# Gated cross-attention block with expert feed-forward and quantised output projection

A Trainium2 kernel in raw Bass, and a series of changes to it. Each change is traced through the code, then its result is given.

The kernel handles one batch element per trip of a loop that the four compute engines run `B` times; the sync engine runs `B - 1` trips and issues the last store after its loop. Each trip does a masked multi-head attention, a top-two expert feed-forward, a second attention and a rounded projection, joined by the gated sums `x1`, `x2`, `x3` and `x4`. The tensor engine fills the eight banks of `ps`, the scalar and vector engines read them into on-chip buffers, and the gpsimd engine supplies the reciprocal deviations of the layer norms. All order between engines comes from semaphores that are never reset: `at(name, i, k)` gives the count due after `i` whole trips plus `k` posts of the current one, with `PER` holding the posts of a trip. The `stored` semaphore starts at 1 and gains 16 for each store of `x4`, so the vector engine asks for `i * 16 + 1` before it rewrites that buffer.

## The inputs

The reference program's inputs, by name, type and shape:

~~~text
x: float32 [4, 512, 128]
ctx_1024: float32 [4, 154, 128]
mask_BxSxS2_ik1: int32 [4, 512, 154]
g_xattn: float32 [2]
g_ffn: float32 [2]
L0_xattn_Wq: float32 [16, 128, 8]
L0_xattn_Wk: float32 [16, 128, 8]
L0_xattn_Wv: float32 [16, 128, 8]
L0_xattn_Wu: float32 [128, 128]
L0_xattn_bu: float32 [128]
L0_ffn_Wg: float32 [128, 8]
L0_ffn_W1: float32 [8, 128, 256]
L0_ffn_W2: float32 [8, 256, 128]
L1_xattn_Wq: float32 [128, 128]
L1_xattn_bq: float32 [128]
L1_xattn_Wk: float32 [128, 128]
L1_xattn_bk: float32 [128]
L1_xattn_Wv: float32 [128, 128]
L1_xattn_bv: float32 [128]
L1_xattn_Wr: float32 [128, 128]
L1_xattn_br: float32 [128]
L1_ffn_kernel: bfloat16 [128, 128]
L1_ffn_input_scale: float32 [1]
L1_ffn_kernel_scale: float32 [1]
L1_ffn_bias: bfloat16 [128]
~~~

## The kernel

This version passes the check below. Parts that the changes do not touch are left out, as marked.

~~~python
from contextlib import ExitStack
import concourse.bass as bass
from concourse import mybir
P = 128
ALU = mybir.AluOpType
ACT = mybir.ActivationFunctionType
X = mybir.AxisListType.X
F32 = mybir.dt.float32
BF16 = mybir.dt.bfloat16
F16 = mybir.dt.float16
I32 = mybir.dt.int32
U32 = mybir.dt.uint32
H, DK = 16, 8
HG = 4
NG = H // HG
ROWS = P // HG
MROW = 3 * DK
E_N, F_N = 8, 256
FC = E_N * F_N // P
WS = 64.0
MASKED = -1.0e30
EPS = 1e-5
TWO_PI = 6.283185307179586
TWO_PI_HI = 6.28125
TWO_PI_LO = TWO_PI - TWO_PI_HI
PI = 3.1415925
ROUND = 12582912.0
W_COLS = {}
# ... lines 29 to 34 left out
W_TOTAL = _at
W_EARLY = W_COLS["wg"][0]
C_COLS = {"ident": (0, 128), "lo_q": (128, 129), "lo_k": (129, 130), "one": (130, 131), "iota": (131, 139)}
C_TOTAL = 139
def flamingo_gated(nc, x, ctx_t, mask, wts, w1, w2, kern, kbias, consts, out):
    B, S, D = x.shape
    T = ctx_t.shape[2]
    ST = S // P
    T0 = P
    TR = T - T0
    TH = T // 2
# ... lines 46 to 49 left out
    with ExitStack() as stack:
        def sb(name, shape, dt):
            return stack.enter_context(nc.sbuf_tensor(name, shape, dt))
        def sem(name):
            return stack.enter_context(nc.semaphore(name))
# ... lines 55 to 76 left out
        eps = sb("eps", [P, ST], F32)
        carrier = sb("carrier", [P, 1], F32)
        khat = sb("khat", [P, B, T], F32)
        ctx_all = sb("ctx_all", [P, B, T], F32)
# ... lines 81 to 84 left out
        def w(name):
            a, b = W_COLS[name]
            return w_sb[:, a:b]
        def cst(name):
            a, b = C_COLS[name]
            return c_sb[:, a:b]
# ... lines 91 to 161 left out
        ps = stack.enter_context(nc.psum_tensor("ps", [P, 8, 512], F32))
        def bank(n):
            return ps[:, n, :]
        def bank16(n, dt):
            return ps[:, n, :].bitcast(dt)
# ... lines 167 to 172 left out
        attn_w_set, ffn_w_set, dve_setup = map(sem, ["attn_w_set", "ffn_w_set", "dve_setup"])
        x_loaded, ctx_loaded, mask_loaded, stored = map(sem, ["x_loaded", "ctx_loaded", "mask_loaded", "stored"])
        dve_step, pool_step = sem("dve_step"), sem("pool_step")
        DVE_STEPS, POOL_STEPS = 34, 4
        PER = {
            "ctx_rem_ready": 1, "mask_zero": 1, "bias_ready": 1, "bias_tr": 1, "bias_t_ready": 1,
            "k_mm": 1, "k_hi_ready": 1, "k_ready": 1, "v_mm": 1, "v_ready": 1,
            "var_ready": 4, "rstd_ready": 4, "xn_ready": 4, "xn_tr": 3, "xn_t_ready": 2,
            "q_mm": NG, "q_hi_ready": NG, "q_ready": NG,
            "max_mm": NG * ST, "max_done": NG * ST, "max_tr": NG, "q_shifted": NG,
            "score_mm": NG * (HG + 1), "probs_ready": NG * (HG + 1), "av_mm": NG, "av_ready": NG,
            "av_tr": NG, "att_ready": NG, "att_tr": 1, "att_t_ready": 1, "y0_mm": 1,
            "y0_read": 1, "x1_ready": 1, "xhi_ready": 1, "xlo_ready": 1, "gate_mm": 1,
            "gate_read": 1, "gap_ready": 1, "e_gap_ready": 1, "comb_ready": 1, "comb_tr": 1,
            "comb_t_ready": 1, "cbc_mm": E_N, "up_mm": FC, "h_ready": FC, "hc_ready": FC,
            "down_mm": FC, "ffn_t_ready": 1, "ffn_tr": 1, "x2_ready": 1, "q1_mm": 1,
            "q1_ready": 1, "s1_mm": 1, "nmax1_ready": 1, "p1_ready": ST, "p1_tr": 1,
            "p1a_ready": 1, "p1b_ready": 1, "o1_mm": 1, "x3_ready": 1, "xq_ready": 1,
            "xq_tr": 1, "xq_t_ready": 1, "y1_mm": 1, "y1_ready": 1, "x4_ready": 1,
        }
        SEM = {name: sem(name) for name in PER}
        def at(name, i, k=None):
            return i * PER[name] + (PER[name] if k is None else k)
        def alone(eng):
            eng.wait_ge(consts_in, 16)
        block = stack.enter_context(nc.Block())
        @block.sync
        def _(sp):
            sp.dma_start(x_in[:, :, :], x_v[0, :, :, :]).then_inc(x_loaded, 16)
            sp.dma_start(c_sb[:, :], consts[:, :]).then_inc(consts_in, 16)
            sp.dma_start(w_sb[:, 0:W_EARLY], wts[:, 0:W_EARLY]).then_inc(early_in, 16)
            sp.dma_start(ctx_sb[:, :], ctx_t[0, :, :]).then_inc(ctx_loaded, 16)
            sp.dma_start(mask_sb[:, :, :], mask_v[0, :, :, :]).then_inc(mask_loaded, 16)
            sp.dma_start(w_sb[:, W_EARLY:W_TOTAL], wts[:, W_EARLY:W_TOTAL]).then_inc(late_in, 16)
            sp.dma_start(ctx_all[:, :, :], ctx_t.rearrange("b d t -> d b t")).then_inc(ctx_all_in, 16)
            sp.dma_start(kern_sb[:, :], kern[:, :]).then_inc(kern_in, 16)
            sp.dma_start(kbias_sb[:, :], kbias[:, :]).then_inc(kern_in, 16)
            sp.dma_start(w1_sb[:, :], w1[:, :]).then_inc(w1_in, 16)
            sp.dma_start(w2_sb[:, :, :], w2.rearrange("p (c d) -> p c d", d=D)).then_inc(w2_in, 16)
            sp.sem_inc(stored, 1)
            with sp.Fori(0, B - 1) as i:
                sp.wait_ge(SEM["v_mm"], at("v_mm", i))
                sp.wait_ge(SEM["ctx_rem_ready"], at("ctx_rem_ready", i))
                sp.dma_start(ctx_sb[:, :], ctx_t[bass.ds(i + 1, 1), :, :].rearrange("a d t -> (a d) t")
                             ).then_inc(ctx_loaded, 16)
                sp.wait_ge(SEM["mask_zero"], at("mask_zero", i))
                sp.dma_start(mask_sb[:, :, :],
                             mask_v[bass.ds(i + 1, 1), :, :, :].rearrange("a p s t -> (a p) s t")
                             ).then_inc(mask_loaded, 16)
                sp.wait_ge(SEM["x1_ready"], at("x1_ready", i))
                sp.dma_start(x_in[:, :, :],
                             x_v[bass.ds(i + 1, 1), :, :, :].rearrange("a p s d -> (a p) s d")
                             ).then_inc(x_loaded, 16)
                sp.wait_ge(SEM["x4_ready"], at("x4_ready", i))
                sp.dma_start(out_v[bass.ds(i, 1), :, :, :].rearrange("a p s d -> (a p) s d"), x4[:, :, :]
                             ).then_inc(stored, 16)
            sp.wait_ge(SEM["x4_ready"], at("x4_ready", B - 1))
            sp.dma_start(out_v[B - 1, :, :, :], x4[:, :, :]).then_inc(stored, 16)
            sp.wait_ge(stored, 16 * B + 1)
        @block.gpsimd
        def _(pool):
            for t in (kdiag, krem, vaug, vrem, neg_max, comb, ctx_rem, wq_rep, wk_rep):
                nc.gpsimd.memset(t[:], 0.0).then_inc(zeros_set, 1)
            nc.gpsimd.memset(bias_rem[:], MASKED).then_inc(zeros_set, 1)
            nc.gpsimd.memset(half_neg[:], -0.5).then_inc(zeros_set, 1)
            nc.gpsimd.memset(eps[:], EPS).then_inc(zeros_set, 1)
            pool.wait_ge(zeros_set, 12)
            nc.gpsimd.memset(vaug[:, :, DK:DK + 1], 1.0).then_inc(ones_set, 1)
            for j in range(HG):
                pool.wait_ge(ones_set, j + 1)
                nc.gpsimd.memset(vrem[ROWS * j:ROWS * j + ROWS, :, j, DK:DK + 1], 1.0).then_inc(ones_set, 1)
            with pool.Fori(0, B) as i:
                steps = [0]
                def settled(ins):
                    steps[0] += 1
                    ins.then_inc(pool_step, 1)
                    pool.wait_ge(pool_step, i * POOL_STEPS + steps[0])
                for n in range(4):
                    pool.wait_ge(SEM["var_ready"], at("var_ready", i, n + 1))
                    settled(nc.gpsimd.tensor_tensor(var_e[:, :], mv[:, :, 1], eps[:, :], ALU.add))
                    nc.gpsimd.tensor_tensor(rstd[:, :], var_e[:, :], half_neg[:, :], ALU.pow
                                            ).then_inc(SEM["rstd_ready"], 1)
                assert steps[0] == POOL_STEPS
        @block.scalar
        def _(act):
            act.wait_ge(early_in, 16)
# ... lines 259 to 266 left out
            with act.Fori(0, B) as i:
# ... lines 268 to 281 left out
                def av_copy(g):
                    act.wait_ge(SEM["av_mm"], at("av_mm", i, g + 1))
                    if g >= 2:
                        act.wait_ge(SEM["av_tr"], at("av_tr", i, g - 1))
                    nc.scalar.activation(av_t[:, g % 2, :], bank(6), ACT.Copy).then_inc(SEM["av_ready"], 1)
                for g in range(NG):
                    for j in range(HG + 1):
                        n = (HG + 1) * g + j
                        act.wait_ge(SEM["score_mm"], at("score_mm", i, n + 1))
                        if g >= 2 and j == 0:
                            act.wait_ge(SEM["av_mm"], at("av_mm", i, g - 1))
# ... lines 293 to 321 left out
                for s in range(ST):
                    nc.scalar.activation(p1[:, s, :], s1_ps[:, s, :], ACT.Exp, bias=nmax1[:, s:s + 1],
                                         accum_out=sum1[:, s:s + 1]).then_inc(SEM["p1_ready"], 1)
                act.wait_ge(SEM["p1_tr"], at("p1_tr", i))
                nc.scalar.activation(p1_t[0:TH, 0, :], ps[0:TH, 4, :], ACT.Copy).then_inc(SEM["p1a_ready"], 1)
                act.wait_ge(SEM["xq_tr"], at("xq_tr", i))
                nc.scalar.activation(xq_t[:, :], bank16(7, BF16)[:, 0:S], ACT.Copy
                                     ).then_inc(SEM["xq_t_ready"], 1)
                act.wait_ge(SEM["y1_mm"], at("y1_mm", i))
                nc.scalar.activation(y_s[:, :, :].rearrange("p s d -> p (s d)"), bank(6), ACT.Copy,
                                     scale=s_prod[:, 0:1]).then_inc(SEM["y1_ready"], 1)
        @block.vector
        def _(dve):
            setup = [0]
            def set_up(ins):
                setup[0] += 1
                ins.then_inc(dve_setup, 1)
                dve.wait_ge(dve_setup, setup[0])
            def round_e4m3(step, v, n, dst):
                step(nc.vector.tensor_scalar(fe[:, 0:n], v.bitcast(I32), 0x7F800000, None, ALU.bitwise_and))
                step(nc.vector.tensor_scalar(fc[:, 0:n], fe[:, 0:n].bitcast(F32), 2.0 ** -6, 1.5 * 2.0 ** 20,
                                             ALU.max, ALU.mult))
                step(nc.vector.tensor_tensor(fw[:, 0:n], v, fc[:, 0:n], ALU.add))
                step(nc.vector.tensor_tensor(fq[:, 0:n], fw[:, 0:n], fc[:, 0:n], ALU.subtract))
                step(nc.vector.tensor_tensor(fo[:, 0:n], fq[:, 0:n], fq[:, 0:n], ALU.mult))
                step(nc.vector.tensor_scalar(fn[:, 0:n], fo[:, 0:n], 448.0 ** 2, 3.0e38, ALU.is_gt, ALU.mult))
                step(nc.vector.tensor_scalar(fo[:, 0:n], fn[:, 0:n], 3.0e38, 0.0, ALU.mult, ALU.mult))
                return nc.vector.tensor_tensor(dst, fo[:, 0:n], fq[:, 0:n], ALU.add)
# ... lines 350 to 376 left out
                                           ps[:, 2:4, 0:2 * T], w("br1"), None, ALU.add))
            set_up(nc.vector.tensor_scalar(zf, zf, TWO_PI / 4, None, ALU.add))
            set_up(nc.vector.tensor_scalar(nf, zf, 1.0 / TWO_PI, ROUND, ALU.mult, ALU.add))
            set_up(nc.vector.tensor_scalar(nf, nf, ROUND, None, ALU.subtract))
            set_up(nc.vector.scalar_tensor_tensor(out=rf, in0=nf, scalar=-TWO_PI_HI, in1=zf,
                                                  op0=ALU.mult, op1=ALU.add))
            set_up(nc.vector.scalar_tensor_tensor(out=zf, in0=nf, scalar=-TWO_PI_LO, in1=rf,
                                                  op0=ALU.mult, op1=ALU.add))
            nc.vector.tensor_scalar(rf, zf, PI, -PI, ALU.min, ALU.max).then_inc(z_reduced, 1)
            dve.wait_ge(w1_in, 16)
            w1_hf = w1_hi[:, :, :].rearrange("p c f -> p (c f)")
            w1_lf = w1_lo[:, :, :].rearrange("p c f -> p (c f)")
            set_up(nc.vector.tensor_scalar(w1_s[:, :], w1_sb[:, :], WS, None, ALU.mult))
            set_up(nc.vector.tensor_copy(w1_hf, w1_s[:, :]))
            nc.vector.tensor_tensor(w1_lf, w1_s[:, :], w1_hf, ALU.subtract).then_inc(ffn_w_set, 1)
            dve.wait_ge(gates_set, 1)
            dve.wait_ge(ones_set, HG + 1)
            with dve.Fori(0, B) as i:
                steps = [0]
                def settled(ins):
                    steps[0] += 1
                    ins.then_inc(dve_step, 1)
                    dve.wait_ge(dve_step, i * DVE_STEPS + steps[0])
                def layer_norm(n, src, dst):
                    for s in range(ST):
                        last = nc.vector.bn_stats(stats[:, s, :], src[:, s, :])
                    settled(last)
                    nc.vector.memset(carrier[:, :], 0.0)
                    for s in range(ST):
                        last = nc.vector.bn_aggr(mv[:, s, :], stats[:, s, :])
                    last.then_inc(SEM["var_ready"], 1)
                    dve.wait_ge(SEM["rstd_ready"], at("rstd_ready", i, n + 1))
                    by = rstd
                    if n == 0:
                        settled(nc.vector.tensor_tensor(rstd_q[:, :], rstd[:, :], keep[:, :], ALU.mult))
                        by = rstd_q
                    for s in range(ST):
                        last = nc.vector.tensor_scalar(dst[:, s, :], src[:, s, :], mv[:, s, 0:1],
                                                       by[:, s:s + 1], ALU.subtract, ALU.mult)
                    last.then_inc(SEM["xn_ready"], 1)
                dve.wait_ge(ctx_loaded, i * 16 + 16)
                nc.vector.tensor_copy(ctx_rem[:, :, 0:TR],
                                      ctx_sb[:, T0:T].unsqueeze(1).broadcast_to([P, HG, TR])
                                      ).then_inc(SEM["ctx_rem_ready"], 1)
                dve.wait_ge(mask_loaded, i * 16 + 16)
                nc.vector.tensor_scalar(is_zero[:, :, :], mask_sb[:, :, :], 0.0, None, ALU.is_equal
                                        ).then_inc(SEM["mask_zero"], 1)
                dve.wait_ge(SEM["mask_zero"], at("mask_zero", i))
                settled(nc.vector.tensor_reduce(all_zero[:, :], is_zero[:, :, :], X, ALU.min))
                settled(nc.vector.tensor_scalar(keep[:, :], all_zero[:, :], -1.0, 1.0, ALU.mult, ALU.add))
                settled(nc.vector.tensor_scalar(fill[:, :], keep[:, :], MASKED, None, ALU.mult))
                nc.vector.tensor_tensor(bias_st[:, :, :], is_zero[:, :, :],
                                        fill[:, :].unsqueeze(2).broadcast_to([P, ST, T]), ALU.mult)
                for j in range(HG):
                    last = nc.vector.tensor_tensor(bias_rem[:, :, j, 0:TR], is_zero[:, :, T0:T],
                                                   fill[:, :].unsqueeze(2).broadcast_to([P, ST, TR]), ALU.mult)
                last.then_inc(SEM["bias_ready"], 1)
                dve.wait_ge(SEM["k_hi_ready"], at("k_hi_ready", i))
                for j in range(HG):
                    r = slice(ROWS * j, ROWS * j + ROWS)
                    last = nc.vector.scalar_tensor_tensor(out=kdiag[r, :, j, :], in0=k_hi[r, :, :],
                                                          scalar=cst("lo_k")[r, :], in1=k_ps[r, :, :],
                                                          op0=ALU.mult, op1=ALU.add)
                settled(last)
                for j in range(HG):
                    r = slice(ROWS * j, ROWS * j + ROWS)
                    last = nc.vector.tensor_copy(krem[r, :, j, 0:TR], kdiag[r, :, j, T0:T])
                last.then_inc(SEM["k_ready"], 1)
                dve.wait_ge(SEM["v_mm"], at("v_mm", i))
                nc.vector.tensor_copy(vaug[:, :, 0:DK], ps[:, 4, 0:P].rearrange("p (h k) -> p h k", k=DK))
                for j in range(HG):
                    r = slice(ROWS * j, ROWS * j + ROWS)
                    nc.vector.tensor_copy(vrem[r, :, j, 0:DK],
                                          ps[r, 4, P:2 * P].rearrange("p (g j k) -> p g j k", j=HG, k=DK)[:, :, j, :])
                nc.vector.tensor_tensor(v1[0:TH, :, :], ps[0:TH, 4, 2 * P:4 * P].rearrange("p (c d) -> p c d", c=2),
                                        w("bv1")[0:TH, :].unsqueeze(1).broadcast_to([TH, 2, D]), ALU.add
# ... lines 453 to 460 left out
                def row_max(g):
                    for s in range(ST):
                        n = ST * g + s
                        u = n % 2
                        dve.wait_ge(SEM["max_mm"], at("max_mm", i, n + 1))
                        nc.vector.tensor_reduce(
                            neg_max[:, g % 2, s, :].rearrange("p (j r) -> p j r", r=ROWS)[:, :, MROW],
                            ps[:, 2 * u:2 * u + 2, 0:2 * T].rearrange("p a (h t) -> p a h t", t=T),
                            X, ALU.max, negate=True).then_inc(SEM["max_done"], 1)
                def shift(g):
                    dve.wait_ge(SEM["max_tr"], at("max_tr", i, g + 1))
                    nc.vector.tensor_tensor(qst[:, g, :], qst[:, g, :], bank16(7, F16)[:, 0:S], ALU.add
                                            ).then_inc(SEM["q_shifted"], 1)
                def normalize(g):
                    dve.wait_ge(SEM["av_tr"], at("av_tr", i, g + 1))
                    o = bank(7).rearrange("p (s j r) -> p s j r", s=ST, r=ROWS)
                    settled(nc.vector.reciprocal(inv_sum[:, :, :], o[:, :, :, DK]))
                    nc.vector.tensor_tensor(
                        att[:, :, ROWS * g:ROWS * g + ROWS].rearrange("p s (j k) -> p s j k", k=DK),
                        o[:, :, :, 0:DK], inv_sum[:, :, :].unsqueeze(3).broadcast_to([P, ST, HG, DK]), ALU.mult
                    ).then_inc(SEM["att_ready"], 1)
                row_max(0)
                row_max(1)
                shift(0)
                for g in range(NG):
                    if g + 2 < NG:
                        row_max(g + 2)
                    if g + 1 < NG:
                        shift(g + 1)
                    if g >= 1:
                        normalize(g - 1)
                normalize(NG - 1)
                dve.wait_ge(SEM["y0_mm"], at("y0_mm", i))
                nc.vector.tensor_tensor(y_b[:, :, :], bank(6).rearrange("p (s d) -> p s d", d=D),
                                        w("bu0").unsqueeze(1).broadcast_to([P, ST, D]), ALU.add
                                        ).then_inc(SEM["y0_read"], 1)
                dve.wait_ge(SEM["y0_read"], at("y0_read", i))
                nc.vector.scalar_tensor_tensor(out=x1[:, :, :], in0=y_b[:, :, :], scalar=gates[:, 0:1],
                                               in1=x_in[:, :, :], op0=ALU.mult, op1=ALU.add
                                               ).then_inc(SEM["x1_ready"], 1)
                dve.wait_ge(SEM["x1_ready"], at("x1_ready", i))
                layer_norm(1, x1, xn)
                dve.wait_ge(SEM["xhi_ready"], at("xhi_ready", i))
                nc.vector.tensor_tensor(xn_lo[:, :], bank(7), xn_hi[:, :], ALU.subtract
                                        ).then_inc(SEM["xlo_ready"], 1)
                dve.wait_ge(SEM["gate_mm"], at("gate_mm", i))
                nc.vector.tensor_copy(logits[:, :, :], bank(6)[:, 0:ST * E_N].rearrange("p (s e) -> p s e", e=E_N)
                                      ).then_inc(SEM["gate_read"], 1)
                alone(dve)
                dve.wait_ge(SEM["gate_read"], at("gate_read", i))
                for s in range(ST):
                    last = nc.vector.max(top8[:, s, :], logits[:, s, :])
                settled(last)
                nc.vector.tensor_tensor(gap[:, :], top8[:, :, 1], top8[:, :, 0], ALU.subtract
                                        ).then_inc(SEM["gap_ready"], 1)
                for s in range(ST):
                    last = nc.vector.max_index(top_i[:, s, :], top8[:, s, :], logits[:, s, :])
                settled(last)
                settled(nc.vector.tensor_copy(top_f[:, :, :], top_i[:, :, 0:2]))
                dve.wait_ge(SEM["e_gap_ready"], at("e_gap_ready", i))
                settled(nc.vector.tensor_scalar(gw[:, 0, :], e_gap[:, :], 1.0, None, ALU.add))
                settled(nc.vector.reciprocal(gw[:, 1, :], gw[:, 0, :]))
                nc.vector.tensor_tensor(gw[:, 2, :], e_gap[:, :], gw[:, 1, :], ALU.mult)
                for k in range(2):
                    settled(nc.vector.tensor_tensor(pick[:, k, :, :],
                                                    cst("iota").unsqueeze(1).broadcast_to([P, ST, E_N]),
                                                    top_f[:, :, k].unsqueeze(2).broadcast_to([P, ST, E_N]),
                                                    ALU.is_equal))
                    settled(nc.vector.tensor_tensor(pick[:, k, :, :], pick[:, k, :, :],
                                                    gw[:, k + 1, :].unsqueeze(2).broadcast_to([P, ST, E_N]),
                                                    ALU.mult))
                settled(nc.vector.tensor_tensor(pick[:, 2, :, :], pick[:, 0, :, :], pick[:, 1, :, :], ALU.add))
                settled(nc.vector.tensor_copy(comb[:, :, 0:E_N], pick[:, 2, :, :]))
                nc.vector.tensor_tensor(comb[:, :, E_N:2 * E_N], pick[:, 2, :, :], comb[:, :, 0:E_N],
                                        ALU.subtract).then_inc(SEM["comb_ready"], 1)
                for f in range(FC):
# ... lines 537 to 548 left out
                dve.wait_ge(SEM["x2_ready"], at("x2_ready", i))
                layer_norm(2, x2, xn)
                dve.wait_ge(SEM["s1_mm"], at("s1_mm", i))
                nc.vector.tensor_reduce(nmax1[:, :], s1_ps, X, ALU.max, negate=True
                                        ).then_inc(SEM["nmax1_ready"], 1)
                dve.wait_ge(SEM["p1_ready"], at("p1_ready", i))
                settled(nc.vector.reciprocal(r1[:, :], sum1[:, :]))
                nc.vector.tensor_scalar(r1g[:, :], r1[:, :], gates[:, 2:3], None, ALU.mult)
                dve.wait_ge(SEM["p1_tr"], at("p1_tr", i))
                nc.vector.tensor_copy(p1_t[0:TH, 1, :], ps[0:TH, 5, :]).then_inc(SEM["p1b_ready"], 1)
                dve.wait_ge(SEM["p1b_ready"], at("p1b_ready", i))
                dve.wait_ge(SEM["o1_mm"], at("o1_mm", i))
                for s in range(ST):
                    last = nc.vector.scalar_tensor_tensor(out=x3[:, s, :], in0=bank(6)[:, D * s:D * s + D],
                                                          scalar=r1g[:, s:s + 1], in1=x2[:, s, :],
                                                          op0=ALU.mult, op1=ALU.add)
                last.then_inc(SEM["x3_ready"], 1)
                dve.wait_ge(SEM["x3_ready"], at("x3_ready", i))
                layer_norm(3, x3, xb)
                dve.wait_ge(SEM["xn_ready"], at("xn_ready", i))
                settled(nc.vector.tensor_scalar(fv[:, :], xb[:, :, :].rearrange("p s d -> p (s d)"),
                                                s_inv[:, 0:1], None, ALU.mult))
                round_e4m3(settled, fv[:, :], ST * D, xq[:, :, :].rearrange("p s d -> p (s d)")
                           ).then_inc(SEM["xq_ready"], 1)
                dve.wait_ge(SEM["y1_ready"], at("y1_ready", i))
                settled(nc.vector.tensor_tensor(y_sb[:, :, :], y_s[:, :, :],
                                                kbias_sb[:, :].unsqueeze(1).broadcast_to([P, ST, D]), ALU.add))
                dve.wait_ge(stored, i * 16 + 1)
                nc.vector.scalar_tensor_tensor(out=x4[:, :, :], in0=y_sb[:, :, :], scalar=gates[:, 3:4],
                                               in1=x3[:, :, :], op0=ALU.mult, op1=ALU.add
                                               ).then_inc(SEM["x4_ready"], 1)
                assert steps[0] == DVE_STEPS, steps[0]
        @block.tensor
        def _(pe):
            pe.wait_ge(late_in, 16)
            pe.wait_ge(ctx_all_in, 16)
            for h in range(2):
                last = nc.tensor.matmul(ps[:, h, 0:2 * T], w("wk1"),
                                        ctx_all[:, 2 * h:2 * h + 2, :].rearrange("p b t -> p (b t)"),
                                        start=True, stop=True)
            last.then_inc(kc_mm, 1)
            pe.wait_ge(kc_ready, 1)
            for h in range(2):
                last = nc.tensor.matmul(ps[:, 2 + h, 0:2 * T], w("wr1"),
                                        kz[:, 2 * h:2 * h + 2, :].rearrange("p b t -> p (b t)"),
                                        start=True, stop=True)
            last.then_inc(z_mm, 1)
            pe.wait_ge(attn_w_set, 1)
            def transposes(dst, src, idn):
                for s in range(ST):
                    last = nc.tensor.transpose(dst[:, P * s:P * s + P], src[:, s, :], idn)
                return last
            with pe.Fori(0, B) as i:
                pe.wait_ge(ctx_loaded, i * 16 + 16)
                pe.wait_ge(z_reduced, 1)
                for g in range(NG):
                    last = nc.tensor.matmul(k_ps[:, g, :], wk_rep[:, HG * g:HG * g + HG, :].rearrange(
                        "p h r -> p (h r)"), ctx_sb[:, :], start=True, stop=True)
                last.then_inc(SEM["k_mm"], 1)
                pe.wait_ge(SEM["ctx_rem_ready"], at("ctx_rem_ready", i))
                nc.tensor.matmul(ps[:, 4, 0:P], ctx_sb[:, 0:T0], w("wv0"), start=True, stop=True)
                nc.tensor.matmul(ps[:, 4, P:2 * P], ctx_rem[:, :, :].rearrange("p j r -> p (j r)"), w("wv0"),
                                 start=True, stop=True)
                for c in range(2):
                    last = nc.tensor.matmul(ps[0:TH, 4, (2 + c) * P:(3 + c) * P], ctx_sb[:, TH * c:TH * c + TH],
                                            w("wv1"), start=True, stop=True)
                last.then_inc(SEM["v_mm"], 1)
                pe.wait_ge(SEM["bias_ready"], at("bias_ready", i))
                b7 = bank16(7, BF16)
                transposes(b7[:, 0:S], bias_st[:, :, 0:T0], identb[:, :])
                transposes(b7[:, S:2 * S], bias_rem[:, :, :, :].rearrange("p s j r -> p s (j r)"), identb[:, :]
                           ).then_inc(SEM["bias_tr"], 1)
                pe.wait_ge(SEM["xn_ready"], at("xn_ready", i, 1))
                transposes(bank(6), xn, ident).then_inc(SEM["xn_tr"], 1)
                pe.wait_ge(SEM["xn_t_ready"], at("xn_t_ready", i, 1))
                for g in range(NG):
                    if g == 0:
                        pe.wait_ge(SEM["v_ready"], at("v_ready", i))
                    elif g >= 2:
                        pe.wait_ge(SEM["q_ready"], at("q_ready", i, g - 1))
                    nc.tensor.matmul(bank(4 + g % 2), wq_rep[:, HG * g:HG * g + HG, :].rearrange(
                        "p h r -> p (h r)"), xn_t[:, :], start=True, stop=True).then_inc(SEM["q_mm"], 1)
                def row_scores(g):
                    pe.wait_ge(SEM["q_ready"], at("q_ready", i, g + 1))
                    if g == 0:
                        pe.wait_ge(SEM["k_ready"], at("k_ready", i))
                    for s in range(ST):
                        n = ST * g + s
                        if n >= 2:
                            pe.wait_ge(SEM["max_done"], at("max_done", i, n - 1))
                        for h in range(2):
                            b = ps[:, 2 * (n % 2) + h, 0:2 * T]
                            nc.tensor.matmul(b, qst[:, g, P * s:P * s + P],
                                             kdiag[:, g, 2 * h:2 * h + 2, :].rearrange("p h t -> p (h t)"),
                                             start=True, stop=False)
                            last = nc.tensor.matmul(b.rearrange("p (h t) -> p h t", h=2), identb[:, :],
                                                    bias_st[:, s, :].unsqueeze(1).broadcast_to([P, 2, T]),
                                                    start=False, stop=True)
                        last.then_inc(SEM["max_mm"], 1)
                def max_rows(g):
                    pe.wait_ge(SEM["max_done"], at("max_done", i, ST * (g + 1)))
                    if g == 0:
                        pe.wait_ge(SEM["bias_t_ready"], at("bias_t_ready", i))
                    if g >= 3:
                        pe.wait_ge(SEM["att_ready"], at("att_ready", i, g - 2))
                    transposes(bank16(7, F16)[:, 0:S], neg_max[:, g % 2, :, :], ident16[:, :]
                               ).then_inc(SEM["max_tr"], 1)
                def scores(g):
                    pe.wait_ge(SEM["q_shifted"], at("q_shifted", i, g + 1))
                    for j in range(HG + 1):
                        n = (HG + 1) * g + j
                        if n >= 2:
                            pe.wait_ge(SEM["probs_ready"], at("probs_ready", i, n - 1))
                        keys = (kdiag[:, g, j, 0:T0] if j < HG else
                                krem[:, g, :, :].rearrange("p j r -> p (j r)"))
                        nc.tensor.matmul(bank(4 + n % 2), keys, qst[:, g, :], start=True, stop=False)
                        nc.tensor.matmul(bank(4 + n % 2), identb[:, :], bias_t[:, j // HG, :],
                                         start=False, stop=True).then_inc(SEM["score_mm"], 1)
                def weighted_v(g):
                    if g == 0:
                        pe.wait_ge(SEM["xn_t_ready"], at("xn_t_ready", i, 1))
                    else:
                        pe.wait_ge(SEM["av_ready"], at("av_ready", i, g))
                    for j in range(HG):
                        pe.wait_ge(SEM["probs_ready"], at("probs_ready", i, (HG + 1) * g + j + 1))
                        nc.tensor.matmul(ps[ROWS * j:ROWS * j + ROWS, 6, :], vaug[:, HG * g + j, :],
                                         probs_t[:, g % 2, j, :], start=True, stop=False, skip_group_check=True)
                    pe.wait_ge(SEM["probs_ready"], at("probs_ready", i, (HG + 1) * (g + 1)))
                    nc.tensor.matmul(bank(6), vrem[:, g, :, :].rearrange("p j r -> p (j r)"),
                                     probs_t[:, g % 2, HG, :], start=False, stop=True, skip_group_check=True
                                     ).then_inc(SEM["av_mm"], 1)
                def values_back(g):
                    pe.wait_ge(SEM["av_ready"], at("av_ready", i, g + 1))
                    pe.wait_ge(SEM["q_shifted"], at("q_shifted", i, min(g + 3, NG)))
                    if g >= 1:
                        pe.wait_ge(SEM["att_ready"], at("att_ready", i, g))
                    transposes(bank(7), av_t[:, g % 2, :].rearrange("p (s q) -> p s q", q=P), ident
                               ).then_inc(SEM["av_tr"], 1)
# ... lines 687 to 700 left out
                values_back(NG - 1)
                pe.wait_ge(SEM["att_ready"], at("att_ready", i))
                transposes(bank(7), att, ident).then_inc(SEM["att_tr"], 1)
                pe.wait_ge(SEM["att_t_ready"], at("att_t_ready", i))
# ... lines 705 to 720 left out
                def up(f):
                    if f >= 4:
                        pe.wait_ge(SEM["h_ready"], at("h_ready", i, f - 3))
                    nc.tensor.matmul(bank(f % 4), w1_hi[:, f, :], xn_hi[:, :], start=True, stop=False)
                    nc.tensor.matmul(bank(f % 4), w1_hi[:, f, :], xn_lo[:, :], start=False, stop=False)
                    nc.tensor.matmul(bank(f % 4), w1_lo[:, f, :], xn_hi[:, :], start=False, stop=True
                                     ).then_inc(SEM["up_mm"], 1)
                def spread(e):
                    if e >= 2:
                        pe.wait_ge(SEM["hc_ready"], at("hc_ready", i, 2 * (e - 1)))
                    nc.tensor.matmul(bank(4 + e % 2), sel[:, e, :], comb_t[:, :], start=True, stop=True
                                     ).then_inc(SEM["cbc_mm"], 1)
                def down(f):
                    pe.wait_ge(SEM["hc_ready"], at("hc_ready", i, f + 1))
                    nc.tensor.matmul(bank(6), w2_sb[:, f, :], hc_sb[:, f % 3, :], start=(f == 0),
                                     stop=(f == FC - 1)).then_inc(SEM["down_mm"], 1)
# ... lines 737 to 765 left out
                for s in range(ST):
                    pe.wait_ge(SEM["p1_ready"], at("p1_ready", i, s + 1))
                    for c in range(2):
                        last = nc.tensor.transpose(ps[0:TH, 4 + c, P * s:P * s + P],
                                                   p1[:, s, TH * c:TH * c + TH], ident)
                last.then_inc(SEM["p1_tr"], 1)
                pe.wait_ge(SEM["p1a_ready"], at("p1a_ready", i))
                pe.wait_ge(SEM["p1b_ready"], at("p1b_ready", i))
                for s in range(ST):
                    for c in range(2):
# ... lines 776 to 779 left out
                transposes(bank16(7, BF16)[:, 0:S], xq, identb[:, :]).then_inc(SEM["xq_tr"], 1)
                pe.wait_ge(SEM["xq_t_ready"], at("xq_t_ready", i))
                pe.wait_ge(SEM["x3_ready"], at("x3_ready", i))
                for s in range(ST):
# ... lines 784 to 786 left out
def kernel(**inputs):
# ... lines 788 to 792 left out
    def rows(v):
        return _np.broadcast_to(v.reshape(1, -1), (P, v.size))
    def heads(v):
        return v.transpose(1, 0, 2).reshape(P, P)
# ... lines 797 to 827 left out
    args = [nc.dram_tensor(n, v.shape, _mybir.dt.from_np(v.dtype), kind="ExternalInput").ap()
            for n, v in arrays.items()]
    out = nc.dram_tensor("out", a["x"].shape, F32, kind="ExternalOutput").ap()
# ... lines 831 to 833 left out
~~~

## The check

Each version is built for the chip and then run in the instruction-level simulator with its race detector on. The run must end, and the outputs must be finite and agree with the reference within bounds. A version can fail by a data race (a PSUM bank conflict among them), a semaphore race, a deadlock, NaN or inf, wrong values, a read of memory that it has not written, or a refusal by the build. The simulator fills memory that was never written with NaN and refuses most reads of bytes that still belong to an earlier tile.

## Change 1, to the kernel above

~~~diff
--- before.py
+++ after.py
@@ -209,7 +209,6 @@
             sp.dma_start(kbias_sb[:, :], kbias[:, :]).then_inc(kern_in, 16)
             sp.dma_start(w1_sb[:, :], w1[:, :]).then_inc(w1_in, 16)
             sp.dma_start(w2_sb[:, :, :], w2.rearrange("p (c d) -> p c d", d=D)).then_inc(w2_in, 16)
-            sp.sem_inc(stored, 1)
             with sp.Fori(0, B - 1) as i:
                 sp.wait_ge(SEM["v_mm"], at("v_mm", i))
                 sp.wait_ge(SEM["ctx_rem_ready"], at("ctx_rem_ready", i))
@@ -228,7 +227,7 @@
                              ).then_inc(stored, 16)
             sp.wait_ge(SEM["x4_ready"], at("x4_ready", B - 1))
             sp.dma_start(out_v[B - 1, :, :, :], x4[:, :, :]).then_inc(stored, 16)
-            sp.wait_ge(stored, 16 * B + 1)
+            sp.wait_ge(stored, 16 * B)
         @block.gpsimd
         def _(pool):
             for t in (kdiag, krem, vaug, vrem, neg_max, comb, ctx_rem, wq_rep, wk_rep):
@@ -415,6 +414,7 @@
                                                        by[:, s:s + 1], ALU.subtract, ALU.mult)
                     last.then_inc(SEM["xn_ready"], 1)
                 dve.wait_ge(ctx_loaded, i * 16 + 16)
+                dve.wait_ge(SEM["v_mm"], at("v_mm", i, 0))
                 nc.vector.tensor_copy(ctx_rem[:, :, 0:TR],
                                       ctx_sb[:, T0:T].unsqueeze(1).broadcast_to([P, HG, TR])
                                       ).then_inc(SEM["ctx_rem_ready"], 1)
@@ -422,6 +422,7 @@
                 nc.vector.tensor_scalar(is_zero[:, :, :], mask_sb[:, :, :], 0.0, None, ALU.is_equal
                                         ).then_inc(SEM["mask_zero"], 1)
                 dve.wait_ge(SEM["mask_zero"], at("mask_zero", i))
+                dve.wait_ge(SEM["score_mm"], at("score_mm", i, 0))
                 settled(nc.vector.tensor_reduce(all_zero[:, :], is_zero[:, :, :], X, ALU.min))
                 settled(nc.vector.tensor_scalar(keep[:, :], all_zero[:, :], -1.0, 1.0, ALU.mult, ALU.add))
                 settled(nc.vector.tensor_scalar(fill[:, :], keep[:, :], MASKED, None, ALU.mult))
@@ -573,7 +574,7 @@
                 dve.wait_ge(SEM["y1_ready"], at("y1_ready", i))
                 settled(nc.vector.tensor_tensor(y_sb[:, :, :], y_s[:, :, :],
                                                 kbias_sb[:, :].unsqueeze(1).broadcast_to([P, ST, D]), ALU.add))
-                dve.wait_ge(stored, i * 16 + 1)
+                dve.wait_ge(stored, i * 16)
                 nc.vector.scalar_tensor_tensor(out=x4[:, :, :], in0=y_sb[:, :, :], scalar=gates[:, 3:4],
                                                in1=x3[:, :, :], op0=ALU.mult, op1=ALU.add
                                                ).then_inc(SEM["x4_ready"], 1)
@@ -601,11 +602,13 @@
             with pe.Fori(0, B) as i:
                 pe.wait_ge(ctx_loaded, i * 16 + 16)
                 pe.wait_ge(z_reduced, 1)
+                pe.wait_ge(SEM["p1_ready"], at("p1_ready", i, 0))
                 for g in range(NG):
                     last = nc.tensor.matmul(k_ps[:, g, :], wk_rep[:, HG * g:HG * g + HG, :].rearrange(
                         "p h r -> p (h r)"), ctx_sb[:, :], start=True, stop=True)
                 last.then_inc(SEM["k_mm"], 1)
                 pe.wait_ge(SEM["ctx_rem_ready"], at("ctx_rem_ready", i))
+                pe.wait_ge(SEM["p1a_ready"], at("p1a_ready", i, 0))
                 nc.tensor.matmul(ps[:, 4, 0:P], ctx_sb[:, 0:T0], w("wv0"), start=True, stop=True)
                 nc.tensor.matmul(ps[:, 4, P:2 * P], ctx_rem[:, :, :].rearrange("p j r -> p (j r)"), w("wv0"),
                                  start=True, stop=True)
@@ -614,17 +617,21 @@
                                             w("wv1"), start=True, stop=True)
                 last.then_inc(SEM["v_mm"], 1)
                 pe.wait_ge(SEM["bias_ready"], at("bias_ready", i))
+                pe.wait_ge(SEM["xq_t_ready"], at("xq_t_ready", i, 0))
                 b7 = bank16(7, BF16)
                 transposes(b7[:, 0:S], bias_st[:, :, 0:T0], identb[:, :])
                 transposes(b7[:, S:2 * S], bias_rem[:, :, :, :].rearrange("p s j r -> p s (j r)"), identb[:, :]
                            ).then_inc(SEM["bias_tr"], 1)
                 pe.wait_ge(SEM["xn_ready"], at("xn_ready", i, 1))
+                pe.wait_ge(SEM["y1_ready"], at("y1_ready", i, 0))
                 transposes(bank(6), xn, ident).then_inc(SEM["xn_tr"], 1)
                 pe.wait_ge(SEM["xn_t_ready"], at("xn_t_ready", i, 1))
                 for g in range(NG):
                     if g == 0:
                         pe.wait_ge(SEM["v_ready"], at("v_ready", i))
-                    elif g >= 2:
+                    elif g == 1:
+                        pe.wait_ge(SEM["p1b_ready"], at("p1b_ready", i, 0))
+                    else:
                         pe.wait_ge(SEM["q_ready"], at("q_ready", i, g - 1))
                     nc.tensor.matmul(bank(4 + g % 2), wq_rep[:, HG * g:HG * g + HG, :].rearrange(
                         "p h r -> p (h r)"), xn_t[:, :], start=True, stop=True).then_inc(SEM["q_mm"], 1)
@@ -649,8 +656,8 @@
                     pe.wait_ge(SEM["max_done"], at("max_done", i, ST * (g + 1)))
                     if g == 0:
                         pe.wait_ge(SEM["bias_t_ready"], at("bias_t_ready", i))
-                    if g >= 3:
-                        pe.wait_ge(SEM["att_ready"], at("att_ready", i, g - 2))
+                    if g >= 2:
+                        pe.wait_ge(SEM["att_ready"], at("att_ready", i, g - 1))
                     transposes(bank16(7, F16)[:, 0:S], neg_max[:, g % 2, :, :], ident16[:, :]
                                ).then_inc(SEM["max_tr"], 1)
                 def scores(g):
~~~

The change counts `stored` from zero, adds waits on counts left by the previous iteration in the vector and tensor streams, and makes `max_rows` wait for a later `att_ready` from `g >= 2`. Two things are to be checked: whether `x4` is rewritten only after its previous store has landed, and whether the `att_ready` that `max_rows(g)` awaits can be posted before the vector engine needs that call's `max_tr`.

The vector engine writes `x4`, and the sync engine's store reads it and adds 16 to `stored`. With the initial increment gone, the count after `n` stores is `16 * n`, so `wait_ge(stored, i * 16)` asks for every increment of the `i` earlier stores. Each store is issued only behind its own `x4_ready`, so two stores never fill the count together. The rewrite of `x4` is ordered.

For `att_ready`, the vector stream runs `row_max(0)`, `row_max(1)`, `shift(0)`, then `row_max(2)`, `shift(1)`, then `row_max(3)`, `shift(2)`, `normalize(0)`. The first post of `att_ready` is in `normalize(0)`. In iteration 0 `shift(2)` waits for `max_tr` at 3.

The calls `max_rows(0)` and `max_rows(1)` bring `max_tr` to 2. `max_rows(2)` now waits for `att_ready` at 1, and `max_rows(3)` for 2. So the third post needs `normalize(0)`, which stands behind `shift(2)` in the vector stream, and `shift(2)` needs the third post. The vector engine holds at `max_tr` 2, the tensor engine at `att_ready` 0, and neither count can move.

Verdict: it deadlocks.

Result: the version deadlocked.

~~~text
DeadlockException: Deadlock detected!
simulate(): machine quiescent with 17 timeline(s) still parked — deadlock:
  Core 0: DVE waits for PE, PE waits for DVE.
  The program has branches, so an instruction said to be still to come may never run.
  Core 0: DVE is stuck at I-637 (TensorTensor, kernel.py:473): max_tr (Sem144) is 2 and must be >= 3. PE I-1049 (Matmult, kernel.py:600) adds 1 on each pass of its loop, and PE is stuck in that loop at I-1179; 3 more instructions would add to it.
  Core 0: PE is stuck at I-1179 (Matmu
~~~

## Change 2, to the kernel above

~~~diff
--- before.py
+++ after.py
@@ -209,7 +209,6 @@
             sp.dma_start(kbias_sb[:, :], kbias[:, :]).then_inc(kern_in, 16)
             sp.dma_start(w1_sb[:, :], w1[:, :]).then_inc(w1_in, 16)
             sp.dma_start(w2_sb[:, :, :], w2.rearrange("p (c d) -> p c d", d=D)).then_inc(w2_in, 16)
-            sp.sem_inc(stored, 1)
             with sp.Fori(0, B - 1) as i:
                 sp.wait_ge(SEM["v_mm"], at("v_mm", i))
                 sp.wait_ge(SEM["ctx_rem_ready"], at("ctx_rem_ready", i))
@@ -228,7 +227,7 @@
                              ).then_inc(stored, 16)
             sp.wait_ge(SEM["x4_ready"], at("x4_ready", B - 1))
             sp.dma_start(out_v[B - 1, :, :, :], x4[:, :, :]).then_inc(stored, 16)
-            sp.wait_ge(stored, 16 * B + 1)
+            sp.wait_ge(stored, 16 * B)
         @block.gpsimd
         def _(pool):
             for t in (kdiag, krem, vaug, vrem, neg_max, comb, ctx_rem, wq_rep, wk_rep):
@@ -415,6 +414,7 @@
                                                        by[:, s:s + 1], ALU.subtract, ALU.mult)
                     last.then_inc(SEM["xn_ready"], 1)
                 dve.wait_ge(ctx_loaded, i * 16 + 16)
+                dve.wait_ge(SEM["v_mm"], at("v_mm", i, 0))
                 nc.vector.tensor_copy(ctx_rem[:, :, 0:TR],
                                       ctx_sb[:, T0:T].unsqueeze(1).broadcast_to([P, HG, TR])
                                       ).then_inc(SEM["ctx_rem_ready"], 1)
@@ -422,6 +422,7 @@
                 nc.vector.tensor_scalar(is_zero[:, :, :], mask_sb[:, :, :], 0.0, None, ALU.is_equal
                                         ).then_inc(SEM["mask_zero"], 1)
                 dve.wait_ge(SEM["mask_zero"], at("mask_zero", i))
+                dve.wait_ge(SEM["score_mm"], at("score_mm", i, 0))
                 settled(nc.vector.tensor_reduce(all_zero[:, :], is_zero[:, :, :], X, ALU.min))
                 settled(nc.vector.tensor_scalar(keep[:, :], all_zero[:, :], -1.0, 1.0, ALU.mult, ALU.add))
                 settled(nc.vector.tensor_scalar(fill[:, :], keep[:, :], MASKED, None, ALU.mult))
@@ -573,7 +574,7 @@
                 dve.wait_ge(SEM["y1_ready"], at("y1_ready", i))
                 settled(nc.vector.tensor_tensor(y_sb[:, :, :], y_s[:, :, :],
                                                 kbias_sb[:, :].unsqueeze(1).broadcast_to([P, ST, D]), ALU.add))
-                dve.wait_ge(stored, i * 16 + 1)
+                dve.wait_ge(stored, i * 16)
                 nc.vector.scalar_tensor_tensor(out=x4[:, :, :], in0=y_sb[:, :, :], scalar=gates[:, 3:4],
                                                in1=x3[:, :, :], op0=ALU.mult, op1=ALU.add
                                                ).then_inc(SEM["x4_ready"], 1)
@@ -606,6 +607,7 @@
                         "p h r -> p (h r)"), ctx_sb[:, :], start=True, stop=True)
                 last.then_inc(SEM["k_mm"], 1)
                 pe.wait_ge(SEM["ctx_rem_ready"], at("ctx_rem_ready", i))
+                pe.wait_ge(SEM["p1a_ready"], at("p1a_ready", i, 0))
                 nc.tensor.matmul(ps[:, 4, 0:P], ctx_sb[:, 0:T0], w("wv0"), start=True, stop=True)
                 nc.tensor.matmul(ps[:, 4, P:2 * P], ctx_rem[:, :, :].rearrange("p j r -> p (j r)"), w("wv0"),
                                  start=True, stop=True)
@@ -614,17 +616,21 @@
                                             w("wv1"), start=True, stop=True)
                 last.then_inc(SEM["v_mm"], 1)
                 pe.wait_ge(SEM["bias_ready"], at("bias_ready", i))
+                pe.wait_ge(SEM["xq_t_ready"], at("xq_t_ready", i, 0))
                 b7 = bank16(7, BF16)
                 transposes(b7[:, 0:S], bias_st[:, :, 0:T0], identb[:, :])
                 transposes(b7[:, S:2 * S], bias_rem[:, :, :, :].rearrange("p s j r -> p s (j r)"), identb[:, :]
                            ).then_inc(SEM["bias_tr"], 1)
                 pe.wait_ge(SEM["xn_ready"], at("xn_ready", i, 1))
+                pe.wait_ge(SEM["y1_ready"], at("y1_ready", i, 0))
                 transposes(bank(6), xn, ident).then_inc(SEM["xn_tr"], 1)
                 pe.wait_ge(SEM["xn_t_ready"], at("xn_t_ready", i, 1))
                 for g in range(NG):
                     if g == 0:
                         pe.wait_ge(SEM["v_ready"], at("v_ready", i))
-                    elif g >= 2:
+                    elif g == 1:
+                        pe.wait_ge(SEM["p1b_ready"], at("p1b_ready", i, 0))
+                    else:
                         pe.wait_ge(SEM["q_ready"], at("q_ready", i, g - 1))
                     nc.tensor.matmul(bank(4 + g % 2), wq_rep[:, HG * g:HG * g + HG, :].rearrange(
                         "p h r -> p (h r)"), xn_t[:, :], start=True, stop=True).then_inc(SEM["q_mm"], 1)
~~~

The change counts `stored` from zero and adds waits, on counts left by the previous iteration, before `ctx_rem`, the mask bias and banks 4 to 7 are rewritten. Two things are to be checked: whether every added wait names a count reachable before the current iteration's own increments, and whether `wait_ge(stored, i * 16)` holds back the write of `x4` until its previous store has landed.

With `k` equal to 0, `at` returns `i * PER[name]`, the total left by `i` finished trips, and 0 in the first. In the vector stream, trip `i - 1` itself waited for `v_mm` at `i` before filling `vaug`. Its `normalize(NG - 1)` waited for `av_tr`, which follows `probs_ready` and so all 20 posts of `score_mm`, giving `20 * i`.

In the tensor stream, trip `i - 1` waited for `p1a_ready` and `p1b_ready` at `i` before the matmuls on `p1_t`, and for `xq_t_ready` at `i` after the `xq` transposes. The wait on `y1_ready` stands behind `xn_ready` at `4 * i + 1`, a post the vector engine makes only after its own wait for `y1_ready` at `i`. Every added count is therefore reached without a post of the current trip.

Each store adds 16 to a count that starts at 0, and store `i` is issued only after `x4_ready` of trip `i`. So `i * 16` is reached only when all 16 increments of store `i - 1` have arrived, and trip 0 asks for 0. The closing `16 * B` equals `B` stores.

Verdict: it passes the check.

Result: the version passed the check.

## Change 3, on top of change 2

~~~diff
--- before.py
+++ after.py
@@ -414,7 +414,6 @@
                                                        by[:, s:s + 1], ALU.subtract, ALU.mult)
                     last.then_inc(SEM["xn_ready"], 1)
                 dve.wait_ge(ctx_loaded, i * 16 + 16)
-                dve.wait_ge(SEM["v_mm"], at("v_mm", i, 0))
                 nc.vector.tensor_copy(ctx_rem[:, :, 0:TR],
                                       ctx_sb[:, T0:T].unsqueeze(1).broadcast_to([P, HG, TR])
                                       ).then_inc(SEM["ctx_rem_ready"], 1)
@@ -602,12 +601,12 @@
             with pe.Fori(0, B) as i:
                 pe.wait_ge(ctx_loaded, i * 16 + 16)
                 pe.wait_ge(z_reduced, 1)
+                pe.wait_ge(SEM["p1_ready"], at("p1_ready", i, 0))
                 for g in range(NG):
                     last = nc.tensor.matmul(k_ps[:, g, :], wk_rep[:, HG * g:HG * g + HG, :].rearrange(
                         "p h r -> p (h r)"), ctx_sb[:, :], start=True, stop=True)
                 last.then_inc(SEM["k_mm"], 1)
                 pe.wait_ge(SEM["ctx_rem_ready"], at("ctx_rem_ready", i))
-                pe.wait_ge(SEM["p1a_ready"], at("p1a_ready", i, 0))
                 nc.tensor.matmul(ps[:, 4, 0:P], ctx_sb[:, 0:T0], w("wv0"), start=True, stop=True)
                 nc.tensor.matmul(ps[:, 4, P:2 * P], ctx_rem[:, :, :].rearrange("p j r -> p (j r)"), w("wv0"),
                                  start=True, stop=True)
@@ -616,7 +615,6 @@
                                             w("wv1"), start=True, stop=True)
                 last.then_inc(SEM["v_mm"], 1)
                 pe.wait_ge(SEM["bias_ready"], at("bias_ready", i))
-                pe.wait_ge(SEM["xq_t_ready"], at("xq_t_ready", i, 0))
                 b7 = bank16(7, BF16)
                 transposes(b7[:, 0:S], bias_st[:, :, 0:T0], identb[:, :])
                 transposes(b7[:, S:2 * S], bias_rem[:, :, :, :].rearrange("p s j r -> p s (j r)"), identb[:, :]
~~~

The change removes the previous-iteration waits on `v_mm`, `p1a_ready` and `xq_t_ready`, and adds one on `p1_ready` before the `k_ps` matmuls. Two things are to be checked: whether `ctx_rem` is rewritten only after the previous iteration's matmul has read it, and whether the scalar engine's reads of banks 4 and 7 are ordered before the tensor engine's next writes there.

`ctx_rem` is written by the vector engine's `tensor_copy` and read by the second `wv0` matmul. `v_mm` is posted by the last `wv1` matmul behind it, and the Trainium skill's page "TensorE: Matmul & The Clock Gate" states that matmuls start and complete in program order, so that post covers the read. In trip `i - 1` the vector engine waits for `v_mm` at `i` before it fills `vaug`. The rewrite of `ctx_rem` in trip `i` stands later in the same stream, so the read is over.

The scalar engine's copy of `ps[0:TH, 4, :]` into `p1_t` posts `p1a_ready`, and its copy of `bank16(7, BF16)` into `xq_t` posts `xq_t_ready`. In trip `i - 1` the tensor engine waits for `p1a_ready` at `i` before the matmuls on `p1_t`, and for `xq_t_ready` at `i` after the `xq` transposes. Its next writes, the `wv0` matmuls into bank 4 and the bias transposes into `b7`, stand behind both waits.

The added wait asks for `i * ST` posts of `p1_ready`. Trip `i - 1` already waited for that count in its `p1` transposes, and trip 0 asks for 0.

Verdict: it passes the check.

Result: the version passed the check.

## Change 4, to the kernel above

~~~diff
--- before.py
+++ after.py
@@ -209,7 +209,6 @@
             sp.dma_start(kbias_sb[:, :], kbias[:, :]).then_inc(kern_in, 16)
             sp.dma_start(w1_sb[:, :], w1[:, :]).then_inc(w1_in, 16)
             sp.dma_start(w2_sb[:, :, :], w2.rearrange("p (c d) -> p c d", d=D)).then_inc(w2_in, 16)
-            sp.sem_inc(stored, 1)
             with sp.Fori(0, B - 1) as i:
                 sp.wait_ge(SEM["v_mm"], at("v_mm", i))
                 sp.wait_ge(SEM["ctx_rem_ready"], at("ctx_rem_ready", i))
~~~

The change removes the sync engine's initial `sp.sem_inc(stored, 1)` and leaves every wait on `stored` as it was. Two things are to be checked: whether the vector engine's `wait_ge(stored, i * 16 + 1)` can be met by the stores issued before it in each iteration, and whether the closing `wait_ge(stored, 16 * B + 1)` can be met by the `B` stores.

In iteration 0 the vector engine reaches `dve.wait_ge(stored, i * 16 + 1)`, which asks for 1. The semaphore starts at 0, and with the initial increment gone it rises through the stores of `x4`, 16 for each.

The first of those stores is in the sync engine's loop, behind `sp.wait_ge(SEM["x4_ready"], at("x4_ready", i))`, which asks for 1 at `i` equal to 0. That post comes from the vector engine's `scalar_tensor_tensor` into `x4`, and this instruction stands directly behind the wait on `stored`. So the vector engine needs `stored` at 1 from a store, the store needs `x4_ready` at 1 from the vector engine, and both counts are 0. The circle is closed in the first trip, and the other engines come to rest waiting, directly or through another engine, for the vector engine's next iteration.

The closing `sp.wait_ge(stored, 16 * B + 1)` is a second fault: `B` stores give `16 * B`, one short. It stands after all the stores, and the sync engine never reaches the first one, so the vector engine's wait stops the run first.

Verdict: it deadlocks.

Result: the version deadlocked.

~~~text
DeadlockException: Deadlock detected!
simulate(): machine quiescent with 41 timeline(s) still parked — deadlock:
  core 0 I-134: parked on SemWait { wait: SyncWait { sync_type: semaphore, id: 134, ant_name: Some("var_ready"), wait_mode: sem_ge_reg, wait_value: None, wait_reg: Some("Pool_tmp_131") }, receive_overhead_ns: 35 }
  core 0 I-136: parked on DeviceAcquire { device: Engine { engine: Pool, component: WAIT_STAGE }, role: OTHER, parts: DeviceParts { mask: 65535, mode: 0 } }
  core 0 I-138: parked on DeviceAcquire { device: Engine { engine: Pool, component: WAIT_STAGE }, role: OTHER, parts: DeviceParts { mask: 65535, mode: 0 } }
  core 0 I-1522: parked on SemWait { wait: SyncWait { sync_type: semaphore, id: 189, ant_name: Some("x4_ready"), wait_mode: sem_ge_reg, wait_value: None, wait_reg: Some("SP_tmp_68") }, receive_overhead_ns: 0 }
[cut]
~~~

## Change 5, on top of change 2

~~~diff
--- before.py
+++ after.py
@@ -602,6 +602,7 @@
             with pe.Fori(0, B) as i:
                 pe.wait_ge(ctx_loaded, i * 16 + 16)
                 pe.wait_ge(z_reduced, 1)
+                pe.wait_ge(SEM["p1_ready"], at("p1_ready", i, 0))
                 for g in range(NG):
                     last = nc.tensor.matmul(k_ps[:, g, :], wk_rep[:, HG * g:HG * g + HG, :].rearrange(
                         "p h r -> p (h r)"), ctx_sb[:, :], start=True, stop=True)
@@ -622,15 +623,12 @@
                 transposes(b7[:, S:2 * S], bias_rem[:, :, :, :].rearrange("p s j r -> p s (j r)"), identb[:, :]
                            ).then_inc(SEM["bias_tr"], 1)
                 pe.wait_ge(SEM["xn_ready"], at("xn_ready", i, 1))
-                pe.wait_ge(SEM["y1_ready"], at("y1_ready", i, 0))
                 transposes(bank(6), xn, ident).then_inc(SEM["xn_tr"], 1)
                 pe.wait_ge(SEM["xn_t_ready"], at("xn_t_ready", i, 1))
                 for g in range(NG):
                     if g == 0:
                         pe.wait_ge(SEM["v_ready"], at("v_ready", i))
-                    elif g == 1:
-                        pe.wait_ge(SEM["p1b_ready"], at("p1b_ready", i, 0))
-                    else:
+                    elif g >= 2:
                         pe.wait_ge(SEM["q_ready"], at("q_ready", i, g - 1))
                     nc.tensor.matmul(bank(4 + g % 2), wq_rep[:, HG * g:HG * g + HG, :].rearrange(
                         "p h r -> p (h r)"), xn_t[:, :], start=True, stop=True).then_inc(SEM["q_mm"], 1)
~~~

The change adds a previous-iteration wait on `p1_ready` before the `k_ps` matmuls and removes those on `y1_ready` before bank 6 and `p1b_ready` before bank 5. Two things are to be checked: whether the wait on `xn_ready` also orders the scalar engine's read of bank 6 into `y_s` before the transposes, and whether the copy from bank 5 into `p1_t` precedes the `g == 1` matmul.

The scalar engine's last instruction of a trip reads `bank(6)` into `y_s` and posts `y1_ready`. The vector engine waits for `y1_ready` at `i` in trip `i - 1`, before it forms `y_sb`. The tensor engine's transposes into bank 6 in trip `i` wait for `xn_ready` at `4 * i + 1`. Trips 0 to `i - 1` supply `4 * i` posts, so the one still needed is made by the vector engine inside trip `i`, behind its own wait for `y1_ready`. The read of bank 6 has completed when that post appears.

Bank 5 is copied by the vector engine from `ps[0:TH, 5, :]` into `p1_t`, which posts `p1b_ready`. The tensor engine itself runs `pe.wait_ge(SEM["p1b_ready"], at("p1b_ready", i))` in every trip, before the matmuls that use `p1_t`. In trip `i - 1` that count is `i`. The `g == 1` matmul writes `bank(5)` in trip `i`, later in the same stream, so the copy is finished.

The new wait asks for `i * ST` posts of `p1_ready`. The transposes of `p1` in trip `i - 1` already waited for that total, and trip 0 asks for 0.

Verdict: it passes the check.

Result: the version passed the check.

## Change 6, to the kernel above

~~~diff
--- before.py
+++ after.py
@@ -506,7 +506,6 @@
                 dve.wait_ge(SEM["gate_mm"], at("gate_mm", i))
                 nc.vector.tensor_copy(logits[:, :, :], bank(6)[:, 0:ST * E_N].rearrange("p (s e) -> p s e", e=E_N)
                                       ).then_inc(SEM["gate_read"], 1)
-                alone(dve)
                 dve.wait_ge(SEM["gate_read"], at("gate_read", i))
                 for s in range(ST):
                     last = nc.vector.max(top8[:, s, :], logits[:, s, :])
@@ -573,7 +572,7 @@
                 dve.wait_ge(SEM["y1_ready"], at("y1_ready", i))
                 settled(nc.vector.tensor_tensor(y_sb[:, :, :], y_s[:, :, :],
                                                 kbias_sb[:, :].unsqueeze(1).broadcast_to([P, ST, D]), ALU.add))
-                dve.wait_ge(stored, i * 16 + 1)
+                dve.wait_ge(stored, i * 16)
                 nc.vector.scalar_tensor_tensor(out=x4[:, :, :], in0=y_sb[:, :, :], scalar=gates[:, 3:4],
                                                in1=x3[:, :, :], op0=ALU.mult, op1=ALU.add
                                                ).then_inc(SEM["x4_ready"], 1)
~~~

The change removes `alone(dve)` ahead of the top-two selection and lowers the vector engine's wait before `x4` from `i * 16 + 1` to `i * 16`. Two things are to be checked: whether another wait orders the load of `c_sb` before the vector engine reads `cst("iota")`, and whether the lowered count on `stored` is reached only once the previous store has finished reading `x4`.

All of `c_sb` arrives by one DMA, `sp.dma_start(c_sb[:, :], consts[:, :])`. In every trip the vector engine reads `cst("lo_k")` for `kdiag`, well ahead of the place where `alone(dve)` stood. That wait therefore never ordered the vector engine's first read of `c_sb`, and whatever orders the `lo_k` column orders `iota`, which is part of the same transfer and is read later in the same stream. This place does not change.

`sp.sem_inc(stored, 1)` is still there, so `stored` is 1 before any store, and store 0 takes it from 1 to 17. In trip 1 the vector engine now waits for 16, which is 1 plus 15 of the store's 16 increments. The Trainium skill's page "DMA: Bandwidth & Descriptors" states that the engines of a DMA finish independently, each posting its own +1, and that only the full 16 means all data has landed.

So the wait can pass while one engine is still reading `x4`, and the `scalar_tensor_tensor` rewrites the buffer under that store. Trip 2 repeats it: 32 is met at 1 + 16 + 15. The store and the rewrite are unordered, on a chip as well.

Verdict: it fails with a semaphore race.

Result: the version failed with a semaphore race.

~~~text
SemaphoreRace: DVE (I-915) waits for semaphore $121 stored >= 16, which can be met part-way through SP (I-95) (incremented it to 17): on hardware the wait may pass before all of it has landed.
~~~
